# A change to a kernel

A Trainium2 kernel in Tile for eight cores. Each change is traced through the code before it is run; then its result is given, and at the end why.

## The inputs

From the reference program:

~~~python
kernel_name = 'mk_sandwich_d1_jaxref_r8_1c7572'
~~~

The reference program's inputs, by name, type and shape, before any split over the cores:

~~~text
L0_attn_hidden_states: bfloat16 [2, 1024, 128]
L0_attn_W_basis: bfloat16 [64, 128]
L0_attn_W_v: bfloat16 [128, 128]
L0_attn_b_v: bfloat16 [128]
L0_attn_W_o: bfloat16 [128, 128]
L0_attn_b_o: bfloat16 [128]
L0_ffn_gate_w: bfloat16 [64, 128]
L0_ffn_gate_bias: bfloat16 [64]
L0_ffn_Wg: bfloat16 [64, 88, 128]
L0_ffn_Wu: bfloat16 [64, 88, 128]
L0_ffn_Wd: bfloat16 [64, 128, 88]
L0_ffn_Sg: bfloat16 [176, 128]
L0_ffn_Su: bfloat16 [176, 128]
L0_ffn_Sd: bfloat16 [128, 176]
~~~

## The kernel

This version passes the check below.

~~~python
import concourse.bass as bass
from concourse import mybir
BF = mybir.dt.bfloat16
F32 = mybir.dt.float32
ACT = mybir.ActivationFunctionType
ALU = mybir.AluOpType
AX = mybir.AxisListType
NEG = -1.0e30
EPS = 1e-5
EVAC = {0, 1, 2, 6, 9, 12, 15, 18}
POOL_SU = {0, 1, 2}
POOL_R = {0, 2, 4, 6, 8, 10, 12, 14, 16, 18}
def input_shard_spec():
    return {"L0_attn_hidden_states": ("core_a", None, None)}
def kernel(tc, ins, outs):
    with tc.manual_schedule():
        _body(tc, tc.nc, ins, outs[0])
def _body(tc, nc, ins, out):
    x_d = ins["L0_attn_hidden_states"][0].rearrange("(f p n) c -> p f n c", f=2, p=128)
    wg_d = ins["L0_ffn_Wg"][:, :, :].rearrange("e i h -> (e i) h")
    wu_d = ins["L0_ffn_Wu"][:, :, :].rearrange("e i h -> (e i) h")
    wd_d = ins["L0_ffn_Wd"][:, :, :]
    with (
        tc.sbuf_pool(name="const", bufs=1) as cp,
        tc.sbuf_pool(name="work", bufs=1) as wp,
        tc.sbuf_pool(name="ffn", bufs=4) as fp,
        tc.psum_pool(name="ps", bufs=1) as ps,
    ):
        def bank(k, dt=F32, name="b"):
            return ps.tile([128, 512 if dt == F32 else 1024], dt, tag=f"b{k}", name=f"{name}_{k}")
        def wt(shape, dt, name):
            return wp.tile(shape, dt, name=name)
        def ct(shape, dt, name):
            return cp.tile(shape, dt, name=name)
        x_sb = ct([128, 2, 4, 128], BF, "x_sb")
        wb = ct([64, 128], BF, "wb")
        wo = ct([128, 128], BF, "wo")
        wv = ct([128, 128], BF, "wv")
        bv = ct([128, 1], BF, "bv")
        bo = ct([1, 128], BF, "bo")
        gw = ct([64, 128], BF, "gw")
        gb = ct([1, 64], BF, "gb")
        sd = ct([128, 176], BF, "sd")
        wgT = ct([128, 5632], BF, "wgT")
        wuT = ct([128, 5632], BF, "wuT")
        wd = ct([128, 128, 44], BF, "wd")
        sgT = ct([128, 176], BF, "sgT")
        suT = ct([128, 176], BF, "suT")
        zt = ct([128, 512], BF, "zt")
        nc.gpsimd.memset(zt[:], 0.0)
        nc.sync.dma_start(out=x_sb[:, 0], in_=x_d[:, 0])
        nc.scalar.dma_start(out=x_sb[:, 1], in_=x_d[:, 1])
        nc.sync.dma_start(out=wb[:], in_=ins["L0_attn_W_basis"][:, :])
        nc.sync.dma_start(out=wo[:], in_=ins["L0_attn_W_o"][:, :])
        nc.gpsimd.dma_start(out=wv[:], in_=ins["L0_attn_W_v"][:, :])
        nc.gpsimd.dma_start(out=bv[:], in_=ins["L0_attn_b_v"][:].rearrange("(p o) -> p o", o=1))
        nc.gpsimd.dma_start(out=bo[:], in_=ins["L0_attn_b_o"][:].rearrange("(o p) -> o p", o=1))
        nc.sync.dma_start_transpose(out=wgT[:], in_=wg_d)
        nc.sync.dma_start_transpose(out=wuT[:], in_=wu_d)
        nc.sync.dma_start(out=wd[0:128:2], in_=wd_d[:, :, 0:44])
        nc.sync.dma_start(out=wd[1:128:2], in_=wd_d[:, :, 44:88])
        nc.sync.dma_start(out=sd[:], in_=ins["L0_ffn_Sd"][:, :])
        nc.sync.dma_start_transpose(out=sgT[:], in_=ins["L0_ffn_Sg"][:, :])
        nc.sync.dma_start_transpose(out=suT[:], in_=ins["L0_ffn_Su"][:, :])
        j_ve = nc.vector.snap(nc.vector.partition_id() % 4)
        epst = ct([128, 1], F32, "epst")
        nc.vector.memset(epst[:], EPS)
        ones = ct([128, 128], BF, "ones")
        nc.vector.memset(ones[:], 1.0)
        halft = ct([128, 1], F32, "halft")
        nc.vector.memset(halft[:], 0.5)
        ones1 = ct([1, 128], BF, "ones1")
        nc.vector.memset(ones1[:], 1.0)
        vaug = ct([128, 8, 129], BF, "vaug")
        nc.vector.memset(vaug[:, :, 128:129], 1.0)
        scr = ct([128, 1], F32, "scr")
        nc.scalar.activation(scr[:], epst[:], ACT.Sqrt)
        m_ac = nc.scalar.snap((3 - nc.scalar.partition_id() % 4) * 128)
        ident = ct([128, 128], BF, "ident")
        nc.gpsimd.affine_select(
            out=ident[:], in_=ones[:], pattern=[[-1, 128]], compare_op=ALU.is_equal, fill=0.0,
            base=0, channel_multiplier=1,
        )
        wq = ct([128, 7, 128], BF, "wq")
        wk = ct([128, 7, 128], BF, "wk")
        for t, sgn in ((wq, 1), (wk, -1)):
            for a, b, base in ((0, 4, 0), (4, 7, -1)):
                nc.gpsimd.affine_select(
                    out=t[:, a:b, :], in_=zt[:, 0 : (b - a) * 128].rearrange("p (n q) -> p n q", q=128),
                    pattern=[[0, b - a], [-sgn, 128]], compare_op=ALU.is_ge, fill=NEG,
                    base=base, channel_multiplier=sgn,
                )
        wq_f = wq[:].rearrange("p n q -> p (n q)")
        wk_f = wk[:].rearrange("p n q -> p (n q)")
        mq = ct([128, 512], BF, "mq")
        mk_ = ct([128, 512], BF, "mk")
        nc.gpsimd.dma_start(out=gw[:], in_=ins["L0_ffn_gate_w"][:, :])
        nc.gpsimd.dma_start(out=gb[:], in_=ins["L0_ffn_gate_bias"][:].rearrange("(o p) -> o p", o=1))
        pw = bank(0)
        def spin(k, n=256):
            for _ in range(k):
                nc.tensor.matmul(pw[:, 0:n], lhsT=zt[:, 0:128], rhs=zt[:, 0:n], start=True, stop=True)
        spin(15)
        pA = bank(1)
        nc.tensor.matmul(pA[:, 0:128], lhsT=wb[:], rhs=wb[:], start=True, stop=True)
        pT = bank(2, BF)
        nc.tensor.transpose(pT[:, 0:128], wo[:], ident[:])
        A_sb = ct([128, 128], BF, "A_sb")
        woT = ct([128, 128], BF, "woT")
        spin(3)
        xn = ct([128, 8, 128], BF, "xn")
        xnT = ct([128, 8, 128], BF, "xnT")
        xqT = ct([128, 256], BF, "xqT")
        xnT_flat = xnT[:].rearrange("p b q -> p (b q)")
        st = [wt([128, 4, 6], F32, f"st{f}") for f in range(2)]
        mv = [wt([128, 4, 2], F32, f"mv{f}") for f in range(2)]
        sdv = [wt([128, 4], F32, f"sdv{f}") for f in range(2)]
        rs = [wt([128, 4], F32, f"rs{f}") for f in range(2)]
        nmr = [wt([128, 4], F32, f"nmr{f}") for f in range(2)]
        def stats(f, n):
            nc.vector.bn_stats(st[f][:, n, :], x_sb[:, f, n, :])
        def aggr(f, n):
            nc.vector.bn_aggr(mv[f][:, n, :], st[f][:, n, :])
        def root(f):
            nc.scalar.activation(sdv[f][:], mv[f][:, :, 1], ACT.Sqrt, bias=epst[:])
        def recip(f):
            nc.vector.reciprocal(rs[f][:], sdv[f][:])
        def negmean(f):
            nc.vector.scalar_tensor_tensor(nmr[f][:], mv[f][:, :, 0], -1.0, rs[f][:], ALU.mult, ALU.mult)
        def norm(f, n, eng):
            o, i = xn[:, f * 4 + n, :], x_sb[:, f, n, :]
            if eng is nc.scalar:
                nc.scalar.activation(o, i, ACT.Identity, scale=rs[f][:, n : n + 1], bias=nmr[f][:, n : n + 1])
            else:
                eng.tensor_scalar(o, i, mv[f][:, n, 0:1], rs[f][:, n : n + 1], ALU.subtract, ALU.mult)
        def turn(f, px):
            for n in range(4):
                nc.tensor.transpose(px[:, n * 128 : (n + 1) * 128], xn[:, f * 4 + n, :], ident[:])
        for n in range(4):
            stats(0, n)
        for n in range(4):
            aggr(0, n)
        stats(1, 0)
        stats(1, 1)
        nc.scalar.copy(mq[:], wq_f[:, bass.ds(m_ac, 512)])
        root(0)
        nc.scalar.copy(A_sb[:], pA[:, 0:128])
        nc.scalar.copy(woT[:], pT[:, 0:128])
        recip(0)
        negmean(0)
        norm(0, 3, nc.gpsimd)
        norm(0, 1, nc.vector)
        norm(0, 2, nc.vector)
        norm(0, 0, nc.scalar)
        stats(1, 2)
        stats(1, 3)
        pM = bank(3)
        nc.tensor.matmul(pM[:, 0:128], lhsT=wv[:], rhs=woT[:], start=True, stop=True)
        pB = bank(4)
        nc.tensor.matmul(pB[0:1, 0:128], lhsT=bv[:], rhs=woT[:], start=True, stop=False)
        nc.tensor.matmul(pB[0:1, 0:128], lhsT=ones1[:, 0:1], rhs=bo[:], start=False, stop=True)
        M_sb = ct([128, 128], BF, "M_sb")
        spin(2)
        px0 = bank(5, BF)
        turn(0, px0)
        pSA = bank(6)
        nc.tensor.matmul(pSA[:], lhsT=ident[:], rhs=mq[:], start=True, stop=False, skip_group_check=True)
        dst0 = xnT[:, 0:4, :].rearrange("p b c -> p (b c)")
        dst1 = xnT[:, 4:8, :].rearrange("p b c -> p (b c)")
        nc.vector.tensor_copy(xqT[:, 0:128], px0[:, bass.ds(j_ve * 128, 128)])
        nc.scalar.copy(dst0[:], px0[:, 0:512])
        for n in range(4):
            aggr(1, n)
        qT = wt([128, 256], BF, "qT")
        pQA = bank(0)
        nc.tensor.matmul(pQA[:, 0:128], lhsT=A_sb[:], rhs=xqT[:, 0:128], start=True, stop=True)
        nc.scalar.copy(qT[:, 0:128], pQA[:, 0:128])
        root(1)
        recip(1)
        negmean(1)
        norm(1, 3, nc.gpsimd)
        norm(1, 1, nc.vector)
        norm(1, 2, nc.vector)
        norm(1, 0, nc.scalar)
        nc.scalar.copy(mk_[:], wk_f[:, bass.ds(m_ac, 512)])
        nc.scalar.copy(M_sb[:], pM[:, 0:128])
        b32 = ct([1, 128], F32, "b32")
        nc.scalar.copy(b32[:], pB[0:1, 0:128])
        bhi = ct([1, 128], BF, "bhi")
        nc.gpsimd.tensor_copy(bhi[:], b32[:])
        blo = ct([1, 128], BF, "blo")
        nc.gpsimd.tensor_tensor(blo[:], b32[:], bhi[:], ALU.subtract)
        def scores_t(k, grp):
            f = 0 if grp < 2 else 1
            qh = 0 if grp == 0 else 1
            pS = bank(k)
            if grp != 1:
                nc.tensor.matmul(
                    pS[:], lhsT=ident[:], rhs=mk_[:], start=True, stop=False, skip_group_check=True
                )
            for n in range(4):
                nc.tensor.matmul(
                    pS[:, n * 128 : (n + 1) * 128], lhsT=xnT[:, f * 4 + n, :], rhs=qT[:, qh * 128 : (qh + 1) * 128],
                    start=(grp == 1 and n == 0), stop=False, skip_group_check=True,
                )
            return pS
        def probs(grp, pS):
            qh = 0 if grp == 0 else 1
            nc.tensor.matmul(
                pS[:].rearrange("p (n q) -> p n q", n=4),
                lhsT=negm[:, qh : qh + 1].to_broadcast([128, 128]),
                rhs=ident[:].unsqueeze(1).to_broadcast([128, 4, 128]),
                start=False, stop=True, skip_group_check=True,
            )
        def expo(grp, pS):
            pe = wt([128, 4, 128], BF, f"pe{grp}")
            nc.scalar.activation(pe[:].rearrange("p n q -> p (n q)"), pS[:], ACT.Exp, scale=0.125)
            return pe
        def vproj(f, pV):
            for n in range(4):
                nc.tensor.matmul(
                    pV[:, n * 128 : (n + 1) * 128], lhsT=xnT[:, f * 4 + n, :], rhs=M_sb[:],
                    start=(n == 0), stop=False, skip_group_check=True,
                )
            for k, b in enumerate((bhi, blo)):
                nc.tensor.matmul(
                    pV[:].rearrange("p (n c) -> p n c", n=4), lhsT=ones1[:],
                    rhs=b[:].unsqueeze(1).to_broadcast([1, 4, 128]),
                    start=False, stop=(k == 1), skip_group_check=True,
                )
        negm = wt([128, 2], BF, "negm")
        nc.tensor.matmul(pSA[:], lhsT=qT[:, 0:128], rhs=xnT_flat[:, 0:512], start=False, stop=True, skip_group_check=True)
        pSB1 = bank(3)
        nc.tensor.matmul(pSB1[:], lhsT=ident[:], rhs=mq[:], start=True, stop=False, skip_group_check=True)
        px1 = bank(1, BF)
        turn(1, px1)
        nc.vector.tensor_copy(xqT[:, 128:256], px1[:, bass.ds(j_ve * 128, 128)])
        nc.scalar.copy(dst1[:], px1[:, 0:512])
        pQB = bank(7)
        nc.tensor.matmul(pQB[:, 0:128], lhsT=A_sb[:], rhs=xqT[:, 128:256], start=True, stop=True)
        nc.scalar.copy(qT[:, 128:256], pQB[:, 0:128])
        nc.vector.tensor_reduce(negm[:, 0:1], pSA[:], AX.X, ALU.max, negate=True)
        pS0 = scores_t(4, 0)
        pSB0 = bank(2)
        nc.tensor.matmul(pSB0[:], lhsT=qT[:, 128:256], rhs=xnT_flat[:, 0:512], start=True, stop=True)
        nc.tensor.matmul(pSB1[:], lhsT=qT[:, 128:256], rhs=xnT_flat[:, 512:1024], start=False, stop=True, skip_group_check=True)
        mB = wt([128, 2], F32, "mB")
        nc.vector.tensor_reduce(mB[:, 0:1], pSB0[:], AX.X, ALU.max)
        nc.vector.tensor_reduce(mB[:, 1:2], pSB1[:], AX.X, ALU.max)
        nc.vector.tensor_reduce(negm[:, 1:2], mB[:], AX.X, ALU.max, negate=True)
        pV0 = bank(5)
        vproj(0, pV0)
        nc.scalar.copy(vaug[:, 0:4, 0:128], pV0[:].rearrange("p (n c) -> p n c", n=4))
        nc.scalar.activation(scr[:], epst[:], ACT.Exp)
        probs(0, pS0)
        pe0 = expo(0, pS0)
        pS1 = scores_t(0, 1)
        pS2 = scores_t(1, 2)
        pV1 = bank(6)
        vproj(1, pV1)
        nc.vector.tensor_copy(vaug[:, 4:8, 0:128], pV1[:].rearrange("p (n c) -> p n c", n=4))
        def attend(pO, srcs, k, total):
            for pe, base in srcs:
                for n in range(4):
                    nc.tensor.matmul(
                        pO[:, 0:129], lhsT=pe[:, n, :], rhs=vaug[:, base + n, :],
                        start=(k == 0), stop=(k == total - 1),
                    )
                    k += 1
        pO = [bank(5, name="pO"), None]
        probs(1, pS1)
        probs(2, pS2)
        attend(pO[0], [(pe0, 0)], 0, 4)
        pe1 = expo(1, pS1)
        pe2 = expo(2, pS2)
        nc.scalar.activation(scr[:], epst[:], ACT.Sqrt)
        pG = bank(4)
        nc.tensor.matmul(pG[:, 0:64], lhsT=ones1[:], rhs=gb[:], start=True, stop=True)
        pT2 = bank(7, BF)
        nc.tensor.transpose(pT2[:, 0:64], gw[:], ident[0:64, 0:64])
        gbias = ct([128, 64], F32, "gbias")
        gwT = ct([128, 64], BF, "gwT")
        pO[1] = bank(6, name="pO")
        attend(pO[1], [(pe1, 0)], 0, 8)
        attend(pO[1], [(pe2, 4)], 4, 8)
        SE = float(EPS ** 0.5)
        hT = ct([128, 256], BF, "hT")
        hTl = ct([128, 256], BF, "hTl")
        x1 = [wt([128, 128], F32, f"x1{b}") for b in range(2)]
        hh = [wt([128, 128], BF, f"hh{b}") for b in range(2)]
        hl = [wt([128, 128], BF, f"hl{b}") for b in range(2)]
        h32 = [wt([128, 128], F32, f"h32{b}") for b in range(2)]
        w = [wt([128, 128], F32, f"w{b}") for b in range(2)]
        cols = {}
        def col(name, b, n=1):
            if (name, b) not in cols:
                cols[name, b] = wt([128, n], F32, f"{name}{b}")
            return cols[name, b]
        def ln_a(b):
            nc.vector.tensor_scalar(col("es", b)[:], pO[b][:, 128:129], SE, 0.0, ALU.mult, ALU.add)
            nc.vector.bn_stats(col("st1", b, 6)[:], pO[b][:, 0:128])
            nc.gpsimd.tensor_tensor(col("e1", b)[:], col("es", b)[:], col("es", b)[:], ALU.mult)
            nc.vector.bn_aggr(col("mv1", b, 2)[:], col("st1", b, 6)[:])
            nc.gpsimd.tensor_tensor(col("ve1", b)[:], col("mv1", b, 2)[:, 1:2], col("e1", b)[:], ALU.add)
            if b == 0:
                nc.gpsimd.tensor_tensor(col("sd1", b)[:], col("ve1", b)[:], halft[:], ALU.pow)
            else:
                nc.scalar.activation(col("sd1", b)[:], col("mv1", b, 2)[:, 1:2], ACT.Sqrt, bias=col("e1", b)[:])
            nc.gpsimd.tensor_tensor(col("e2", b)[:], col("ve1", b)[:], epst[:], ALU.mult)
        def ln_w(b):
            xq = x_sb[:, b, bass.ds(j_ve, 1), :].rearrange("p o c -> p (o c)")
            nc.vector.scalar_tensor_tensor(w[b][:], xq, col("sd1", b)[:], pO[b][:, 0:128], ALU.mult, ALU.add)
        def ln_b(b):
            nc.vector.bn_stats(col("st2", b, 6)[:], w[b][:])
            nc.vector.bn_aggr(col("mv2", b, 2)[:], col("st2", b, 6)[:])
            nc.scalar.activation(col("sd2", b)[:], col("mv2", b, 2)[:, 1:2], ACT.Sqrt, bias=col("e2", b)[:])
        def ln_c(b):
            nc.vector.reciprocal(col("r2", b)[:], col("sd2", b)[:])
            nc.vector.tensor_scalar(
                hh[b][:], w[b][:], col("mv2", b, 2)[:, 0:1], col("r2", b)[:], ALU.subtract, ALU.mult
            )
        def ln_d(b, eng):
            eng.tensor_scalar(
                h32[b][:], w[b][:], col("mv2", b, 2)[:, 0:1], col("r2", b)[:], ALU.subtract, ALU.mult
            )
            eng.tensor_tensor(hl[b][:], h32[b][:], hh[b][:], ALU.subtract)
        def resid(b):
            nc.vector.reciprocal(col("r1", b)[:], col("sd1", b)[:])
            nc.gpsimd.tensor_scalar(
                x1[b][:], w[b][:], col("mv1", b, 2)[:, 0:1], col("r1", b)[:], ALU.subtract, ALU.mult
            )
        def flip(b, k, src, dst, eng):
            pH = bank(k, BF, "pH")
            nc.tensor.transpose(pH[:, 0:128], src[b][:], ident[:])
            d = dst[:, b * 128 : (b + 1) * 128]
            if eng is nc.scalar:
                nc.scalar.copy(d, pH[:, 0:128])
            else:
                eng.tensor_copy(d, pH[:, 0:128])
        def logits(b, k):
            sl = slice(b * 128, (b + 1) * 128)
            pL = bank(k)
            nc.tensor.matmul(pL[:, 0:64], lhsT=hT[:, sl], rhs=gwT[:], start=True, stop=False)
            nc.tensor.matmul(pL[:, 0:64], lhsT=hTl[:, sl], rhs=gwT[:], start=False, stop=True)
            nc.scalar.activation(col("th", b, 64)[:], pL[:, 0:64], ACT.Tanh, scale=0.5)
        def route(b):
            V = nc.vector
            th, sc, sf = col("th", b, 64), col("sc", b, 64), col("sf", b, 64)
            m1, sf2, m2 = col("m1", b, 8), col("sf2", b, 64), col("m2", b, 8)
            gs, t8, gm, mk = col("gs", b, 8), col("t8", b, 8), col("gm", b, 8), col("mk", b, 64)
            v8, mr, wsel, ws = col("v8", b, 8), col("mr", b, 64), col("wsel", b, 64), col("ws", b)
            yield V.scalar_tensor_tensor(sf[:], th[:], 0.5, gbias[:], ALU.mult, ALU.add)
            nc.scalar.activation(sc[:], th[:], ACT.Identity, scale=0.5, bias=halft[:])
            yield V.tensor_reduce(m1[:], sf[:].rearrange("p (g e) -> p g e", g=8), AX.X, ALU.max)
            yield V.match_replace(sf2[:], m1[:], sf[:], NEG)
            yield V.tensor_reduce(m2[:], sf2[:].rearrange("p (g e) -> p g e", g=8), AX.X, ALU.max)
            yield V.tensor_tensor(gs[:], m1[:], m2[:], ALU.add)
            yield V.max(t8[:], gs[:])
            yield V.tensor_scalar(gm[:], gs[:], t8[:, 3:4], None, ALU.is_ge)
            yield V.tensor_tensor(
                mk[:].rearrange("p (g e) -> p g e", g=8), sf[:].rearrange("p (g e) -> p g e", g=8),
                gm[:].unsqueeze(2).to_broadcast([128, 8, 8]), ALU.mult,
            )
            yield V.max(v8[:], mk[:])
            yield V.match_replace(mr[:], v8[:], mk[:], NEG)
            yield V.scalar_tensor_tensor(wsel[:], mr[:], 0.5 * NEG, sc[:], ALU.is_le, ALU.mult, accum_out=ws[:])
            yield V.tensor_scalar(ws[:], ws[:], 1e-20, None, ALU.add)
            yield V.reciprocal(ws[:], ws[:])
            rw = wt([128, 64, 2], BF, f"rw{b}")
            cols["rw", b] = rw
            yield V.tensor_scalar(
                rw[:], wsel[:].unsqueeze(2).to_broadcast([128, 64, 2]), ws[:], 2.5, ALU.mult, ALU.mult
            )
        def step(g, n=1):
            for _ in range(n):
                next(g, None)
        ln_a(0)
        ln_a(1)
        ln_w(0)
        ln_b(0)
        ln_w(1)
        ln_c(0)
        flip(0, 2, hh, hT, nc.scalar)
        ln_b(1)
        nc.scalar.activation(scr[:], epst[:], ACT.Silu)
        ln_d(0, nc.gpsimd)
        ln_c(1)
        flip(1, 3, hh, hT, nc.vector)
        nc.scalar.activation(gbias[:], pG[:, 0:64], ACT.Identity, bias=halft[:])
        nc.scalar.copy(gwT[:], pT2[:, 0:64])
        ring = [0]
        def nxt():
            k = ring[0] % 7
            ring[0] += 1
            return k
        def gate_up(u):
            pg = bank(nxt(), name="pg")
            pu = bank(nxt(), name="pu")
            rows = (128, 128) if u < 22 else (128, 48)
            for pp, wT, sT in ((pg, wgT, sgT), (pu, wuT, suT)):
                for ci in range(2):
                    lhsT = (
                        wT[:, 2 * u + ci : 5632 : 44] if u < 22 else sT[:, ci * 128 : ci * 128 + rows[ci]]
                    )
                    nc.tensor.matmul(
                        pp[0 : rows[ci], ci * 256 : (ci + 1) * 256], lhsT=lhsT, rhs=hT[:], start=True, stop=True
                    )
            s = fp.tile([128, 512], BF, name="s")
            h0 = wt([128, 512], BF, f"h0_{u}")
            if u == 22:
                todo[u] = []
                for ci in range(2):
                    r = rows[ci]
                    sl = slice(ci * 256, (ci + 1) * 256)
                    nc.scalar.activation(s[0:r, sl], pg[0:r, sl], ACT.Silu)
                    todo[u].append((nc.vector, h0[0:r, sl], s[0:r, sl], pu[0:r, sl]))
                return h0
            nc.scalar.activation(s[:], pg[:], ACT.Silu)
            if u in EVAC:
                ub = fp.tile([128, 512], BF, name="ub")
                nc.scalar.copy(ub[:], pu[:])
                todo[u] = [(nc.gpsimd if u in POOL_SU else nc.vector, h0[:], s[:], ub[:])]
            else:
                todo[u] = [(nc.vector, h0[:], s[:], pu[:])]
            return h0
        todo = {}
        def mult(u):
            for eng, o, a, b in todo.pop(u):
                eng.tensor_tensor(o, a, b, ALU.mult)
        hids = {}
        def weigh(u):
            if u == 22:
                hids[u] = h0s[u]
                return
            hids[u] = wt([128, 512], BF, f"hid_{u}")
            eng = nc.gpsimd if u in POOL_R else nc.vector
            eng.tensor_tensor(hids[u][:], h0s[u][:], R2f, ALU.mult)
        h0s = {}
        r0 = route(0)
        r1 = route(1)
        h0s[0] = gate_up(0)
        ln_d(1, nc.vector)
        flip(0, nxt(), hl, hTl, nc.vector)
        flip(1, nxt(), hl, hTl, nc.vector)
        mult(0)
        logits(0, nxt())
        logits(1, nxt())
        h0s[1] = gate_up(1)
        mult(1)
        step(r0, 1)
        step(r1, 1)
        for u in range(2, 7):
            h0s[u] = gate_up(u)
            for _ in range(3):
                step(r0)
                step(r1)
            mult(u)
        step(r0, 9)
        step(r1, 9)
        resid(0)
        resid(1)
        PRE = 7
        pR = bank(nxt())
        for b in range(2):
            nc.tensor.matmul(
                pR[:, b * 128 : (b + 1) * 128], lhsT=cols["rw", b][:].rearrange("p e f -> p (e f)"), rhs=ident[:],
                start=True, stop=True,
            )
        R2 = ct([128, 2, 256], BF, "R2")
        nc.scalar.copy(R2[:], pR[:, 0:256].unsqueeze(1).to_broadcast([128, 2, 256]))
        R2f = R2[:].rearrange("p a t -> p (a t)")
        po = bank(7, name="po")
        order = list(range(23))
        sdT = ct([128, 2, 128], BF, "sdT")
        def down(u, blks=(0, 1)):
            for blk in blks:
                for ci in range(2):
                    r = 128 if u < 22 or ci == 0 else 48
                    wap = wd[:, :, 2 * u + ci] if u < 22 else sdT[0:r, ci, :]
                    first = u == 0 and ci == 0 and blk == 0
                    last = u == 22 and ci == 1 and blk == 1
                    nc.tensor.matmul(
                        po[:, blk * 128 : (blk + 1) * 128],
                        lhsT=hids[u][0:r, ci * 256 + blk * 128 : ci * 256 + (blk + 1) * 128],
                        rhs=wap, start=first, stop=last, skip_group_check=True,
                    )
        nd = 0
        nw = 0
        for u in range(PRE, 23):
            h0s[u] = gate_up(u)
            mult(u)
            for _ in range(2):
                if nw < u:
                    weigh(nw)
                    nw += 1
            if u == 18:
                pT3 = bank(nxt(), BF)
                nc.tensor.transpose(pT3[:, 0:128], sd[:, 0:128], ident[:])
                nc.tensor.transpose(pT3[0:48, 128:256], sd[:, 128:176], ident[:])
                nc.scalar.copy(sdT[:, 0, :], pT3[:, 0:128])
                nc.scalar.copy(sdT[0:48, 1, :], pT3[0:48, 128:256])
            if u >= 12:
                k = 0
                while nd < nw - 2 and k < 3:
                    down(nd)
                    nd += 1
                    k += 1
        while nw < 23:
            weigh(nw)
            nw += 1
        for u in range(nd, 21):
            down(u)
        for blk in range(2):
            for u in range(21, 23):
                down(u, (blk,))
        ov = out[:, :, :].rearrange("b (f p n) c -> p f b (n c)", f=2, p=128)
        nc.scalar.activation(scr[:], epst[:], ACT.Sqrt)
        mine = ct([128, 2, 128], BF, "mine")
        every = ct([128, 2, 8, 128], BF, "every")
        pbs = [po[:, blk * 128 : (blk + 1) * 128] for blk in range(2)]
        y = [col("y", b, 128) for b in range(2)]
        for b in range(2):
            nc.vector.bn_stats(col("stf", b, 6)[:], pbs[b])
            nc.vector.bn_aggr(col("mvf", b, 2)[:], col("stf", b, 6)[:])
            nc.scalar.activation(col("sdf", b)[:], col("mvf", b, 2)[:, 1:2], ACT.Sqrt, bias=epst[:])
            nc.vector.tensor_scalar(y[b][:], pbs[b], col("mvf", b, 2)[:, 0:1], None, ALU.subtract)
            nc.vector.reciprocal(col("rf", b)[:], col("sdf", b)[:])
            nc.vector.scalar_tensor_tensor(mine[:, b, :], y[b][:], col("rf", b)[:], x1[b][:], ALU.mult, ALU.add)
        with tc.collective(replica_groups=[list(range(8))], shared_outs=[every[:]], sems=1) as cc:
            (recv,) = cc.sems
            cc.remote_dma_broadcast_einops(every[:], mine[:], remote_sem=recv, repeat="R p f c -> S p f R c")
            cc.wait_inc(recv, 16, acquire=[every[:]])
        for blk in range(2):
            eng = nc.sync if blk == 0 else nc.scalar
            eng.dma_start(out=ov[:, blk], in_=every[:, blk].rearrange("p (b n) c -> p b (n c)", b=2))
~~~

## The check

Each version is built for the chip and then run in the instruction-level simulator with its race detector on. The run must end, and the outputs must be finite and agree with the reference within bounds. A version can fail by a data race, a semaphore race, a deadlock, NaN or inf, wrong values, a read of memory that it has not written, or a refusal by the build. The simulator fills memory that was never written with NaN and refuses most reads of bytes that still belong to an earlier tile. Tile gives a tile its slot at its first write; tiles of one tag take their slots in the order in which the code first writes them, while other ready work may be reordered; a deadlock over slots is found when the kernel is built. The race detector takes semaphore waits and drains, with what follows from them, as order. Queue order serves between TensorE's matmuls and transposes, except in the row-tile case below; on another engine it does not order a compute instruction's write after an earlier compute instruction's read, whatever the distance. It also counts as data races, when nothing orders them, two engines on one PSUM bank and 32-partition quadrant, reads included; two matmuls from different row tiles of one tiling mode into one bank and quadrant; and two Pool instructions in which different Q7 cores both read or both write the same 16 partitions, the cores being counted from each operand's start partition. A wait on an engine's compute instruction covers its earlier compute instructions. Most reads of SBUF or PSUM bytes last written under another tensor's name are refused, padding included.

## Change 1, to the kernel above

~~~diff
--- before.py
+++ after.py
@@ -7,8 +7,8 @@
 AX = mybir.AxisListType
 NEG = -1.0e30
 EPS = 1e-5
-EVAC = {0, 1, 2, 6, 9, 12, 15, 18}
-POOL_SU = {0, 1, 2}
+EVAC = {0, 1, 2, 3, 4, 7, 10, 13, 16, 19}
+POOL_SU = {0, 1, 3}
 POOL_R = {0, 2, 4, 6, 8, 10, 12, 14, 16, 18}
 def input_shard_spec():
     return {"L0_attn_hidden_states": ("core_a", None, None)}
@@ -46,7 +46,7 @@
         wd = ct([128, 128, 44], BF, "wd")
         sgT = ct([128, 176], BF, "sgT")
         suT = ct([128, 176], BF, "suT")
-        zt = ct([128, 512], BF, "zt")
+        zt = ct([128, 256], BF, "zt")
         nc.gpsimd.memset(zt[:], 0.0)
         nc.sync.dma_start(out=x_sb[:, 0], in_=x_d[:, 0])
         nc.scalar.dma_start(out=x_sb[:, 1], in_=x_d[:, 1])
@@ -86,7 +86,7 @@
         for t, sgn in ((wq, 1), (wk, -1)):
             for a, b, base in ((0, 4, 0), (4, 7, -1)):
                 nc.gpsimd.affine_select(
-                    out=t[:, a:b, :], in_=zt[:, 0 : (b - a) * 128].rearrange("p (n q) -> p n q", q=128),
+                    out=t[:, a:b, :], in_=zt[:, 0:128].unsqueeze(1).to_broadcast([128, b - a, 128]),
                     pattern=[[0, b - a], [-sgn, 128]], compare_op=ALU.is_ge, fill=NEG,
                     base=base, channel_multiplier=sgn,
                 )
@@ -94,8 +94,6 @@
         wk_f = wk[:].rearrange("p n q -> p (n q)")
         mq = ct([128, 512], BF, "mq")
         mk_ = ct([128, 512], BF, "mk")
-        nc.gpsimd.dma_start(out=gw[:], in_=ins["L0_ffn_gate_w"][:, :])
-        nc.gpsimd.dma_start(out=gb[:], in_=ins["L0_ffn_gate_bias"][:].rearrange("(o p) -> o p", o=1))
         pw = bank(0)
         def spin(k, n=256):
             for _ in range(k):
@@ -107,7 +105,7 @@
         nc.tensor.transpose(pT[:, 0:128], wo[:], ident[:])
         A_sb = ct([128, 128], BF, "A_sb")
         woT = ct([128, 128], BF, "woT")
-        spin(3)
+        spin(4)
         xn = ct([128, 8, 128], BF, "xn")
         xnT = ct([128, 8, 128], BF, "xnT")
         xqT = ct([128, 256], BF, "xqT")
@@ -136,60 +134,51 @@
         def turn(f, px):
             for n in range(4):
                 nc.tensor.transpose(px[:, n * 128 : (n + 1) * 128], xn[:, f * 4 + n, :], ident[:])
+        dst0 = xnT[:, 0:4, :].rearrange("p b c -> p (b c)")
+        dst1 = xnT[:, 4:8, :].rearrange("p b c -> p (b c)")
+        qT = wt([128, 256], BF, "qT")
+        M_sb = ct([128, 128], BF, "M_sb")
+        bbc = ct([128, 128], F32, "bbc")
         for n in range(4):
             stats(0, n)
         for n in range(4):
             aggr(0, n)
         stats(1, 0)
+        recip(0)
         stats(1, 1)
-        nc.scalar.copy(mq[:], wq_f[:, bass.ds(m_ac, 512)])
-        root(0)
-        nc.scalar.copy(A_sb[:], pA[:, 0:128])
-        nc.scalar.copy(woT[:], pT[:, 0:128])
-        recip(0)
         negmean(0)
-        norm(0, 3, nc.gpsimd)
         norm(0, 1, nc.vector)
         norm(0, 2, nc.vector)
-        norm(0, 0, nc.scalar)
         stats(1, 2)
         stats(1, 3)
-        pM = bank(3)
-        nc.tensor.matmul(pM[:, 0:128], lhsT=wv[:], rhs=woT[:], start=True, stop=True)
-        pB = bank(4)
-        nc.tensor.matmul(pB[0:1, 0:128], lhsT=bv[:], rhs=woT[:], start=True, stop=False)
-        nc.tensor.matmul(pB[0:1, 0:128], lhsT=ones1[:, 0:1], rhs=bo[:], start=False, stop=True)
-        M_sb = ct([128, 128], BF, "M_sb")
-        spin(2)
+        root(0)
+        nc.scalar.copy(mq[:], wq_f[:, bass.ds(m_ac, 512)])
+        norm(0, 0, nc.scalar)
+        norm(0, 3, nc.gpsimd)
+        nc.scalar.copy(woT[:], pT[:, 0:128])
+        nc.scalar.copy(A_sb[:], pA[:, 0:128])
         px0 = bank(5, BF)
         turn(0, px0)
         pSA = bank(6)
         nc.tensor.matmul(pSA[:], lhsT=ident[:], rhs=mq[:], start=True, stop=False, skip_group_check=True)
-        dst0 = xnT[:, 0:4, :].rearrange("p b c -> p (b c)")
-        dst1 = xnT[:, 4:8, :].rearrange("p b c -> p (b c)")
         nc.vector.tensor_copy(xqT[:, 0:128], px0[:, bass.ds(j_ve * 128, 128)])
-        nc.scalar.copy(dst0[:], px0[:, 0:512])
         for n in range(4):
             aggr(1, n)
-        qT = wt([128, 256], BF, "qT")
-        pQA = bank(0)
+        nc.scalar.copy(dst0[:], px0[:, 0:512])
+        pQA = bank(3)
         nc.tensor.matmul(pQA[:, 0:128], lhsT=A_sb[:], rhs=xqT[:, 0:128], start=True, stop=True)
-        nc.scalar.copy(qT[:, 0:128], pQA[:, 0:128])
+        nc.vector.tensor_copy(qT[:, 0:128], pQA[:, 0:128])
         root(1)
+        pM = bank(4)
+        nc.tensor.matmul(pM[:, 0:128], lhsT=wv[:], rhs=woT[:], start=True, stop=True)
+        spin(2)
+        nc.scalar.copy(M_sb[:], pM[:, 0:128])
         recip(1)
         negmean(1)
         norm(1, 3, nc.gpsimd)
         norm(1, 1, nc.vector)
         norm(1, 2, nc.vector)
         norm(1, 0, nc.scalar)
-        nc.scalar.copy(mk_[:], wk_f[:, bass.ds(m_ac, 512)])
-        nc.scalar.copy(M_sb[:], pM[:, 0:128])
-        b32 = ct([1, 128], F32, "b32")
-        nc.scalar.copy(b32[:], pB[0:1, 0:128])
-        bhi = ct([1, 128], BF, "bhi")
-        nc.gpsimd.tensor_copy(bhi[:], b32[:])
-        blo = ct([1, 128], BF, "blo")
-        nc.gpsimd.tensor_tensor(blo[:], b32[:], bhi[:], ALU.subtract)
         def scores_t(k, grp):
             f = 0 if grp < 2 else 1
             qh = 0 if grp == 0 else 1
@@ -220,18 +209,23 @@
             for n in range(4):
                 nc.tensor.matmul(
                     pV[:, n * 128 : (n + 1) * 128], lhsT=xnT[:, f * 4 + n, :], rhs=M_sb[:],
-                    start=(n == 0), stop=False, skip_group_check=True,
+                    start=(n == 0), stop=(n == 3), skip_group_check=True,
                 )
-            for k, b in enumerate((bhi, blo)):
-                nc.tensor.matmul(
-                    pV[:].rearrange("p (n c) -> p n c", n=4), lhsT=ones1[:],
-                    rhs=b[:].unsqueeze(1).to_broadcast([1, 4, 128]),
-                    start=False, stop=(k == 1), skip_group_check=True,
-                )
+        def values(f, pV):
+            nc.vector.tensor_tensor(
+                vaug[:, f * 4 : f * 4 + 4, 0:128], pV[:].rearrange("p (n c) -> p n c", n=4),
+                bbc[:].unsqueeze(1).to_broadcast([128, 4, 128]), ALU.add,
+            )
         negm = wt([128, 2], BF, "negm")
         nc.tensor.matmul(pSA[:], lhsT=qT[:, 0:128], rhs=xnT_flat[:, 0:512], start=False, stop=True, skip_group_check=True)
         pSB1 = bank(3)
         nc.tensor.matmul(pSB1[:], lhsT=ident[:], rhs=mq[:], start=True, stop=False, skip_group_check=True)
+        pB = bank(2)
+        nc.tensor.matmul(pB[:, 0:128], lhsT=bv[:].to_broadcast([128, 128]), rhs=woT[:], start=True, stop=False)
+        nc.tensor.matmul(pB[:, 0:128], lhsT=ones1[:], rhs=bo[:], start=False, stop=True)
+        pV0 = bank(5)
+        vproj(0, pV0)
+        spin(3)
         px1 = bank(1, BF)
         turn(1, px1)
         nc.vector.tensor_copy(xqT[:, 128:256], px1[:, bass.ds(j_ve * 128, 128)])
@@ -240,7 +234,10 @@
         nc.tensor.matmul(pQB[:, 0:128], lhsT=A_sb[:], rhs=xqT[:, 128:256], start=True, stop=True)
         nc.scalar.copy(qT[:, 128:256], pQB[:, 0:128])
         nc.vector.tensor_reduce(negm[:, 0:1], pSA[:], AX.X, ALU.max, negate=True)
-        pS0 = scores_t(4, 0)
+        nc.scalar.copy(bbc[:], pB[:, 0:128])
+        nc.scalar.copy(mk_[:], wk_f[:, bass.ds(m_ac, 512)])
+        nc.scalar.activation(scr[:], epst[:], ACT.Exp)
+        spin(2)
         pSB0 = bank(2)
         nc.tensor.matmul(pSB0[:], lhsT=qT[:, 128:256], rhs=xnT_flat[:, 0:512], start=True, stop=True)
         nc.tensor.matmul(pSB1[:], lhsT=qT[:, 128:256], rhs=xnT_flat[:, 512:1024], start=False, stop=True, skip_group_check=True)
@@ -248,17 +245,15 @@
         nc.vector.tensor_reduce(mB[:, 0:1], pSB0[:], AX.X, ALU.max)
         nc.vector.tensor_reduce(mB[:, 1:2], pSB1[:], AX.X, ALU.max)
         nc.vector.tensor_reduce(negm[:, 1:2], mB[:], AX.X, ALU.max, negate=True)
-        pV0 = bank(5)
-        vproj(0, pV0)
-        nc.scalar.copy(vaug[:, 0:4, 0:128], pV0[:].rearrange("p (n c) -> p n c", n=4))
-        nc.scalar.activation(scr[:], epst[:], ACT.Exp)
+        pS0 = scores_t(4, 0)
         probs(0, pS0)
         pe0 = expo(0, pS0)
+        values(0, pV0)
         pS1 = scores_t(0, 1)
         pS2 = scores_t(1, 2)
         pV1 = bank(6)
         vproj(1, pV1)
-        nc.vector.tensor_copy(vaug[:, 4:8, 0:128], pV1[:].rearrange("p (n c) -> p n c", n=4))
+        values(1, pV1)
         def attend(pO, srcs, k, total):
             for pe, base in srcs:
                 for n in range(4):
@@ -274,12 +269,8 @@
         pe1 = expo(1, pS1)
         pe2 = expo(2, pS2)
         nc.scalar.activation(scr[:], epst[:], ACT.Sqrt)
-        pG = bank(4)
-        nc.tensor.matmul(pG[:, 0:64], lhsT=ones1[:], rhs=gb[:], start=True, stop=True)
-        pT2 = bank(7, BF)
-        nc.tensor.transpose(pT2[:, 0:64], gw[:], ident[0:64, 0:64])
-        gbias = ct([128, 64], F32, "gbias")
-        gwT = ct([128, 64], BF, "gwT")
+        nc.gpsimd.dma_start(out=gw[:], in_=ins["L0_ffn_gate_w"][:, :])
+        nc.gpsimd.dma_start(out=gb[:], in_=ins["L0_ffn_gate_bias"][:].rearrange("(o p) -> o p", o=1))
         pO[1] = bank(6, name="pO")
         attend(pO[1], [(pe1, 0)], 0, 8)
         attend(pO[1], [(pe2, 4)], 4, 8)
@@ -296,10 +287,15 @@
             if (name, b) not in cols:
                 cols[name, b] = wt([128, n], F32, f"{name}{b}")
             return cols[name, b]
+        xqs = [x_sb[:, b, bass.ds(j_ve, 1), :].rearrange("p o c -> p (o c)") for b in range(2)]
         def ln_a(b):
-            nc.vector.tensor_scalar(col("es", b)[:], pO[b][:, 128:129], SE, 0.0, ALU.mult, ALU.add)
+            if b == 0:
+                nc.vector.tensor_scalar(col("es", b)[:], pO[b][:, 128:129], SE, 0.0, ALU.mult, ALU.add)
+            else:
+                nc.scalar.activation(col("e1", b)[:], pO[b][:, 128:129], ACT.Square, scale=SE)
             nc.vector.bn_stats(col("st1", b, 6)[:], pO[b][:, 0:128])
-            nc.gpsimd.tensor_tensor(col("e1", b)[:], col("es", b)[:], col("es", b)[:], ALU.mult)
+            if b == 0:
+                nc.gpsimd.tensor_tensor(col("e1", b)[:], col("es", b)[:], col("es", b)[:], ALU.mult)
             nc.vector.bn_aggr(col("mv1", b, 2)[:], col("st1", b, 6)[:])
             nc.gpsimd.tensor_tensor(col("ve1", b)[:], col("mv1", b, 2)[:, 1:2], col("e1", b)[:], ALU.add)
             if b == 0:
@@ -308,14 +304,15 @@
                 nc.scalar.activation(col("sd1", b)[:], col("mv1", b, 2)[:, 1:2], ACT.Sqrt, bias=col("e1", b)[:])
             nc.gpsimd.tensor_tensor(col("e2", b)[:], col("ve1", b)[:], epst[:], ALU.mult)
         def ln_w(b):
-            xq = x_sb[:, b, bass.ds(j_ve, 1), :].rearrange("p o c -> p (o c)")
-            nc.vector.scalar_tensor_tensor(w[b][:], xq, col("sd1", b)[:], pO[b][:, 0:128], ALU.mult, ALU.add)
-        def ln_b(b):
+            nc.vector.scalar_tensor_tensor(w[b][:], xqs[b], col("sd1", b)[:], pO[b][:, 0:128], ALU.mult, ALU.add)
+        def ln_s(b):
             nc.vector.bn_stats(col("st2", b, 6)[:], w[b][:])
+        def ln_g(b):
             nc.vector.bn_aggr(col("mv2", b, 2)[:], col("st2", b, 6)[:])
             nc.scalar.activation(col("sd2", b)[:], col("mv2", b, 2)[:, 1:2], ACT.Sqrt, bias=col("e2", b)[:])
-        def ln_c(b):
+        def ln_r(b):
             nc.vector.reciprocal(col("r2", b)[:], col("sd2", b)[:])
+        def ln_h(b):
             nc.vector.tensor_scalar(
                 hh[b][:], w[b][:], col("mv2", b, 2)[:, 0:1], col("r2", b)[:], ALU.subtract, ALU.mult
             )
@@ -329,20 +326,11 @@
             nc.gpsimd.tensor_scalar(
                 x1[b][:], w[b][:], col("mv1", b, 2)[:, 0:1], col("r1", b)[:], ALU.subtract, ALU.mult
             )
-        def flip(b, k, src, dst, eng):
+        def flip(k, src, dst):
             pH = bank(k, BF, "pH")
-            nc.tensor.transpose(pH[:, 0:128], src[b][:], ident[:])
-            d = dst[:, b * 128 : (b + 1) * 128]
-            if eng is nc.scalar:
-                nc.scalar.copy(d, pH[:, 0:128])
-            else:
-                eng.tensor_copy(d, pH[:, 0:128])
-        def logits(b, k):
-            sl = slice(b * 128, (b + 1) * 128)
-            pL = bank(k)
-            nc.tensor.matmul(pL[:, 0:64], lhsT=hT[:, sl], rhs=gwT[:], start=True, stop=False)
-            nc.tensor.matmul(pL[:, 0:64], lhsT=hTl[:, sl], rhs=gwT[:], start=False, stop=True)
-            nc.scalar.activation(col("th", b, 64)[:], pL[:, 0:64], ACT.Tanh, scale=0.5)
+            for b in range(2):
+                nc.tensor.transpose(pH[:, b * 128 : (b + 1) * 128], src[b][:], ident[:])
+            nc.vector.tensor_copy(dst[:], pH[:, 0:256])
         def route(b):
             V = nc.vector
             th, sc, sf = col("th", b, 64), col("sc", b, 64), col("sf", b, 64)
@@ -371,23 +359,33 @@
             yield V.tensor_scalar(
                 rw[:], wsel[:].unsqueeze(2).to_broadcast([128, 64, 2]), ws[:], 2.5, ALU.mult, ALU.mult
             )
+        def logits(b, k):
+            sl = slice(b * 128, (b + 1) * 128)
+            pL = bank(k)
+            nc.tensor.matmul(pL[:, 0:64], lhsT=hT[:, sl], rhs=gwT[:], start=True, stop=False)
+            nc.tensor.matmul(pL[:, 0:64], lhsT=hTl[:, sl], rhs=gwT[:], start=False, stop=True)
+            nc.scalar.activation(col("th", b, 64)[:], pL[:, 0:64], ACT.Tanh, scale=0.5)
         def step(g, n=1):
             for _ in range(n):
                 next(g, None)
+        gbias = ct([128, 64], F32, "gbias")
+        gwT = ct([128, 64], BF, "gwT")
         ln_a(0)
         ln_a(1)
         ln_w(0)
-        ln_b(0)
         ln_w(1)
-        ln_c(0)
-        flip(0, 2, hh, hT, nc.scalar)
-        ln_b(1)
+        ln_s(0)
+        ln_s(1)
+        ln_g(0)
+        ln_g(1)
         nc.scalar.activation(scr[:], epst[:], ACT.Silu)
+        ln_r(0)
+        ln_r(1)
+        ln_h(0)
+        ln_h(1)
         ln_d(0, nc.gpsimd)
-        ln_c(1)
-        flip(1, 3, hh, hT, nc.vector)
-        nc.scalar.activation(gbias[:], pG[:, 0:64], ACT.Identity, bias=halft[:])
-        nc.scalar.copy(gwT[:], pT2[:, 0:64])
+        spin(4)
+        flip(2, hh, hT)
         ring = [0]
         def nxt():
             k = ring[0] % 7
@@ -440,8 +438,13 @@
         r1 = route(1)
         h0s[0] = gate_up(0)
         ln_d(1, nc.vector)
-        flip(0, nxt(), hl, hTl, nc.vector)
-        flip(1, nxt(), hl, hTl, nc.vector)
+        pG = bank(nxt())
+        nc.tensor.matmul(pG[:, 0:64], lhsT=ones1[:], rhs=gb[:], start=True, stop=True)
+        nc.scalar.activation(gbias[:], pG[:, 0:64], ACT.Identity, bias=halft[:])
+        pT2 = bank(nxt(), BF)
+        nc.tensor.transpose(pT2[:, 0:64], gw[:], ident[0:64, 0:64])
+        nc.vector.tensor_copy(gwT[:], pT2[:, 0:64])
+        flip(nxt(), hl, hTl)
         mult(0)
         logits(0, nxt())
         logits(1, nxt())
@@ -449,7 +452,7 @@
         mult(1)
         step(r0, 1)
         step(r1, 1)
-        for u in range(2, 7):
+        for u in range(2, 6):
             h0s[u] = gate_up(u)
             for _ in range(3):
                 step(r0)
@@ -459,7 +462,7 @@
         step(r1, 9)
         resid(0)
         resid(1)
-        PRE = 7
+        PRE = 6
         pR = bank(nxt())
         for b in range(2):
             nc.tensor.matmul(
~~~

### Trace

1. The diff, in order.
 - Constants: `EVAC` grows to ten units. `POOL_SU` becomes {0, 1, 3}.
 - `zt` shrinks to [128, 256], and the `affine_select` input becomes a broadcast of its first 128 columns.
 - The `gw` and `gb` loads move behind the Exp work. `spin(3)` becomes `spin(4)`.
 - First layer norm: `recip(0)`, `negmean(0)`, `norm(0, 1)` and `norm(0, 2)` move, and so does `root(0)`. Tiles `sdv0`, `rs0`, `nmr0`.
 - `pQA` goes to bank 3 and `pM` to bank 4. `pB` goes to bank 2, now 128 partitions tall.
 - The `bhi`/`blo` split goes. `bbc` is added, and `values` adds it into `vaug`.
 - `pV0` and the Exp warm-up move, and more spins are added.
 - `pG` and `pT2` move to ring banks. `flip` handles both halves in one bank.
 - `ln_b` and `ln_c` are split into `ln_s`, `ln_g`, `ln_r`, `ln_h`. `spin(4)` precedes `flip(2, hh, hT)`.
 - The route loop becomes 2..5, and `PRE` becomes 6.

2. `zt` and its readers. `spin` reads `zt[:, 0:128]` and `zt[:, 0:256]`, both inside 256 columns. The select for (0, 4) reads 128 columns repeated 4 times, and (4, 7) repeats them 3 times. The output `t[:, a:b, :]` has the same [128, n, 128] shape. All values are zero, so the result is unchanged. The broadcast step lies in a free dimension, with partitions still from dim 0. No access leaves the tile.

3. First layer norm, in code order:
 - four `stats(0, n)`, then four `aggr(0, n)`, which write `mv0[:, 0..3, :]`;
 - `stats(1, 0)`;
 - `recip(0)`: `nc.vector.reciprocal(rs[f][:], sdv[f][:])`, with f = 0;
 - `stats(1, 1)`, then `negmean(0)`, reading `rs0`;
 - `norm(0, 1, nc.vector)` and `norm(0, 2, nc.vector)`, reading `rs0`;
 - `stats(1, 2)`, `stats(1, 3)`, and only then `root(0)`: `nc.scalar.activation(sdv[f][:], ...)`.
 Question: does any earlier line write `sdv0`? It is created by `wt([128, 4], F32, f"sdv{f}")`, which is a `tile()` call and writes nothing. `sdv` occurs only in `root` and `recip`. The former order was `root(0)`, two copies, `recip(0)`. So `recip(0)` reads 4 fp32 values per partition that nobody has written.

4. Can scheduling repair step 3? Dependencies are taken from the access history in code order. With the read first, the pair `recip(0)` then `root(0)` is write-after-read: `root(0)` must wait for `recip(0)`, not the reverse. Reordering of ready work keeps that edge, so no legal schedule gives `recip(0)` the roots of `mv0`. For f = 1 the order is `root(1)`, `pM`, `recip(1)`, which is sound, so only half 0 is struck. `rs0` then feeds `nmr0`, all four `norm(0, n)`, `xnT` and everything behind them.

5. What form does that take? `sdv0` has its own tag in the `work` pool, so no older tile of that tag lends it bytes. Its slot comes at its first write, which is `root(0)`, later than the read. Either the read touches bytes never written under that name, or the build stops on a tile that has no slot yet. The printed lines do not show a separate builder check, so the plain reading is a read of unwritten memory. NaN in `rs0` would be its consequence, not the first event.

6. `pw` and bank 0. `pw = bank(0)` is spun 15, 4, 2, 3 and 2 times, then `pS1 = scores_t(0, 1)` first-writes another tile of tag `b0`, with `bufs=1`. Afterwards `spin(4)` before `flip(2, hh, hT)` writes `pw` again. Question: can `pS1` obtain its slot? Release of `pw` depends on all its accessors, the last `spin(4)` included. Formerly `pQA` followed on bank 0 with no later spin. If TensorE keeps code order under `manual_schedule`, `pS1` waits for `spin(4)`, which queues behind it: a cycle. The spins read only `zt` and need no result of `pS1`, so as ready work they may be hoisted, and the cycle then vanishes. The lines that settle which happens are not printed. This is a second, uncertain fault, and it would be a deadlock at build.

7. Remaining banks.
 - Bank 3: `pQA`, read by the vector copy into `qT[:, 0:128]`, then `pSB1`.
 - Bank 4: `pM`, read into `M_sb`, then `pS0`.
 - Bank 2: `pT`, `pB`, `pSB0`, `pH`. `woT` is copied before `pB`, and `bbc` before `pSB0`.
 - Bank 5: `px0`, `pV0`, `pO`. `values(0, pV0)` is coded before `attend(pO[0], ...)`.
 - Bank 6: `pSA` is reduced before `pV1`, and `values(1, pV1)` precedes `pO[1]`.
 Every reader is coded before the next tile's first write, so these hand-overs close.

8. The value bias. `pB` takes `bv` broadcast over 128 columns as `lhsT` and `woT` as `rhs`, so each of the 128 output rows holds the same bias row. The `bo` matmul adds with `start=False` over the same columns. `bbc` is F32, and `values` adds it to PSUM with one PSUM input only, which the Trainium skill's PSUM page allows. It covers `f * 4` to `f * 4 + 3`, columns 0..127, leaving the ones column alone.

9. Second norm. For b = 1, `e1` is now Square(SE · x) from ScalarE, equal to `es` squared. `ln_g(b)` writes `sd2` before `ln_r(b)` reads it, and `ln_h` follows. `flip` writes 256 columns of one BF bank and copies them to the full `hT`. No such inversion appears here.

10. Routing count. One step, then 4 × 3 = 12, then 9: 22 calls for a generator of 14 yields, so `rw` is written before `pR`. The ring after `gate_up(0)` uses banks 0 and 1; `pG` 2, `pT2` 3, `flip` 4, logits 5 and 6, then 0 again. `gbias` and `gwT` are written before `route` and `logits` use them. Gate_up for u = 0..5 precedes the loop from `PRE` = 6, so u = 6 is made once, and the last trip is 22.

11. Weighing. Step 3 is certain on every legal schedule: `recip(0)` reads `sdv0` before its only writer. Step 6 would come earlier, at build, but only if TensorE order is rigid. The forecast is a failure by a read of unwritten memory, with a build-time deadlock as the main alternative.

Verdict before the run: it reads memory that it has not written, or goes out of bounds (chance of passing: 4 in 100).

### Result

The version deadlocked.

~~~text
concourse.bass_interp.DeadlockException: Deadlock detected!
Tile b_0_312 (needed by I-313, InstMatmult from kernel.py::191) is waiting for a slot of tag 'b0' of pool 'ps' (bufs=1); all of that tag's slots are held by b_0_172.
If the tiles on a line above must be live at the same time, raise bufs= for their tag or give some of them another tag.
Core 0, ins I-314, InstMatmult from kernel.py::191 deadlocked waiting for instruction I-313, InstMatmult from kernel.py::191 to start in instruction I-314
Core 0, ins I-315, InstMatmult from kernel.py::191 deadlocked waiting for instruction I-314, InstMatmult from kernel.py::191 to start in instruction I-315
Core 0, ins I-318, InstMatmult from kernel.py::187 deadlocked waiting for instruction I-316, InstMatmult from kernel.py::191 to start in instruction I-318
Core 0, ins I-319, InstMatmult from kernel.py::191 deadlocked waiting for instruction I-318, InstMatmult from kernel.py::187 to start in instruction I-319
Core 0, ins I-320, InstMatmult from kernel.py::191 deadlocked waiting for instruction I-318, InstMatmult from kernels/tile_own_d
~~~

## Trying a fix

Step 6: `b_0_172` is `pw`, held for the late `spin(4)`; `b_0_312` is `pS1`, whose first matmul is I-313. I-314 to I-319 queue behind; the line after I-320 is cut. A fresh `pw` before `spin(4)` ends the cycle. Step 3's inversion is mended too: `root(0)` precedes `recip(0)`.

~~~diff
--- before.py
+++ after.py
@@ -145,4 +145,5 @@
             aggr(0, n)
         stats(1, 0)
+        root(0)
         recip(0)
         stats(1, 1)
@@ -152,5 +153,4 @@
         stats(1, 2)
         stats(1, 3)
-        root(0)
         nc.scalar.copy(mq[:], wq_f[:, bass.ds(m_ac, 512)])
         norm(0, 0, nc.scalar)
@@ -385,4 +385,5 @@
         ln_h(1)
         ln_d(0, nc.gpsimd)
+        pw = bank(0)
         spin(4)
         flip(2, hh, hT)
~~~

The first `pw` now ends with the spins before `pS1`. The second follows `expo(1, pS1)` and is released before `gate_up(0)` takes bank 0, so both hand-overs go forward. `root(0)` needs only the four `aggr(0, n)` and stays first among those ScalarE operations. No tag or space is added. The remaining risk is another fault among the many moved lines, such as a bank hand-over or the new value bias. Chance of passing: 87 in 100.

The patched version passed the check.

The pass confirms that a second `pw` on bank 0 ends the cycle and that both edits together suffice; it was not run on a chip. The `root(0)` edit was not tested alone. "`root(0)` needs only the four `aggr(0, n)`" is false: it also reads `epst[:]`, written earlier. "I-314 to I-319 queue behind" is not exact either: the printed lines show I-314, I-315, I-318, I-319 and I-320 waiting, name I-316 only as what I-318 waits for, and do not name I-317; the line cut short is that of I-320 itself. The patch cures the deadlock and keeps all spins; by the code, bank 7, free between `pQB` and `po`, would also serve the late ones.

## Why change 1 failed

Under Tile a tag with `bufs=1` has one slot, given up only after the last accessor of its tile; the message shows that TensorE kept its written order across tiles, so a use of `pw` behind the first write of `pS1` can never free the slot. In the kernel before the change the spins of 15, 3 and 2 all preceded `pQA = bank(0)`, which protected these lines.

On a chip. The build stops while the instructions are being ordered, so no program exists and nothing reaches a chip.

The trace in hindsight. Step 6 had the cycle: "`pS1` waits for `spin(4)`, which queues behind it". It then let it go with "as ready work they may be hoisted" and "The lines that settle which happens are not printed". That hoist was assumed; `with tc.manual_schedule():` was printed, and the kernel gives its order by hand.

Step 11 then ranked step 3 first, as certain on every schedule. It had itself written that step 6 "would come earlier, at build", so it had the stage right; it ranked the deadlock second because it doubted that TensorE order is rigid, and that doubt was the error.

Steps 3 and 4 hold from the code. How that inversion alone fails is not run; in the patched version `root(0)` stands after `stats(1, 0)` and directly before `recip(0)`. Step 7's bank list leaves out banks 1 and 7; their hand-overs (`pA` to `px1` to `pS2`, and `pQB` to `po`) close as well. The counts in steps 6 and 10 recount correctly.

To carry over. When a change adds a late use of a tile from a `bufs=1` tag, look for another tile of that tag whose first write must come before that use, by the kept order of one engine, as here, or through a chain of waits over several; such a cycle stops the build ahead of any fault that the simulator would find.
